# A change to a kernel

A Trainium2 kernel in raw Bass. Each change is traced through the code before it is run; then its result is given, and at the end why.

## The inputs

From the reference program:

~~~python
kernel_name = 'mk_sandwich_d2_jaxref_r8_50a198'
~~~

The reference program's inputs, by name, type and shape:

~~~text
L0_attn_x: float32 [16, 256, 128]
L0_attn_Wq: float32 [128, 128]
L0_attn_Wk: float32 [128, 128]
L0_attn_Wv: float32 [128, 128]
L0_attn_Wo: float32 [128, 128]
L0_ffn_wqkv: float32 [2, 128, 1536]
L0_ffn_q_scale: float32 [2, 64]
L0_ffn_k_scale: float32 [2, 64]
L0_ffn_wo: float32 [2, 512, 128]
L0_ffn_ln_g: float32 [2, 128]
L0_ffn_ln_b: float32 [2, 128]
L0_ffn_w1: float32 [2, 128, 682]
L0_ffn_b1: float32 [2, 682]
L0_ffn_w2: float32 [2, 341, 128]
L0_ffn_b2: float32 [2, 128]
L1_attn_W_in: float32 [128, 512]
L1_attn_conv_w: float32 [256, 4]
L1_attn_conv_b: float32 [256]
L1_attn_W_x: float32 [256, 96]
L1_attn_W_dt: float32 [64, 256]
L1_attn_b_dt: float32 [256]
L1_attn_A_log: float32 [256, 16]
L1_attn_D: float32 [256]
L1_attn_W_out: float32 [256, 128]
L1_ffn_w_gate: int32 [384, 128]
L1_ffn_w_up: int32 [384, 128]
L1_ffn_w_down: int32 [128, 384]
~~~

## The kernel

This version passes the check below. Parts that the changes do not touch are left out, as marked.

~~~python
import numpy as np
from contextlib import ExitStack, contextmanager
import concourse.bass as bass
from concourse import mybir
F32 = mybir.dt.float32
I32 = mybir.dt.int32
F32R = mybir.dt.float32r
ALU = mybir.AluOpType
ACT = mybir.ActivationFunctionType
AX = mybir.AxisListType
P = 128
BATCH, SEQ, DIM = 16, 256, 128
TPB = SEQ // P
NT = BATCH * TPB
LN_EPS = 1e-5
LEN_SCALE = 2.0 ** 8
AH, ADK = 16, 8
AG = 4
DEPTH, FH, FD, WIN = 2, 8, 64, 64
INNER = FH * FD
HID = DIM * 4 * 2 // 3
HCH = [(0, 114), (114, 114), (228, 113)]
MASKED = 1e30
DIN, NST, DTR, NCONV = 256, 16, 64, 4
CH = DIN // P
HID1 = 384
def shape_constants():
# ... lines 28 to 36 left out
    cosr, sinr = np.tile(cos, (AH, 1)), np.tile(sin * sign, (AH, 1))
# ... lines 38 to 71 left out
def flat(ap):
    return ap.rearrange("p a c -> p (a c)")
def build(nc, d, out, stop=99):
    ctx = ExitStack()
    names = {}
    def sb(name, shape, dt=F32):
        return ctx.enter_context(nc.sbuf_tensor(name, shape, dt))
    stage_semaphores = []
    def sem(name):
        stage_semaphores[-1].append(nc.alloc_semaphore(name=name))
        return stage_semaphores[-1][-1]
    @contextmanager
    def stage():
        stage_semaphores.append([])
        yield
        nc.clear_and_free_semaphores(stage_semaphores.pop())
        nc.all_engine_barrier()
    with ctx:
        X = sb("X", [P, NT, DIM])
        Z = sb("Z", [P, NT, DIM])
        Y = sb("Y", [P, NT, DIM])
        STAT = sb("STAT", [P, NT, 6])
        RSTD = sb("RSTD", [P, NT])
        NMR = sb("NMR", [P, NT])
        EPS = sb("EPS", [P, 2])
        ident = sb("ident", [P, P])
        ps = ctx.enter_context(nc.psum_tensor("ps", [P, 8, 512], F32))
        xv = d["x"].rearrange("b (t p) d -> p (b t) d", p=P)
        ov = out.rearrange("b (t p) d -> p (b t) d", p=P)
        x_in = nc.alloc_semaphore(name="x_in")
        passed = {}
        def wait_alone(e, semaphore, value):
            if e.engine not in passed:
                passed[e.engine] = nc.alloc_semaphore(name=f"passed_{len(passed)}")
            e.wait_ge(semaphore, value)
            e.sem_inc(passed[e.engine], 1)
# ... lines 108 to 110 left out
            def _(e):
                e.dma_start(X[:, :, :], xv).then_inc(x_in, 16)
                e.wait_ge(x_in, 16)
            @block.gpsimd
            def _(e):
                e.memset(ident[:, :], 0.0).then_inc(ident_zero, 1)
                e.memset(EPS[:, 0:1], LN_EPS)
                e.memset(EPS[:, 1:2], 1e-24)
                e.wait_ge(ident_zero, 1)
                e.affine_select(out=ident[:, :], in_=ident[:, :], compare_op=ALU.not_equal, fill=1.0,
                                base=0, pattern=[[-1, P]], channel_multiplier=1).then_inc(ident_made, 1)
        def norm_stats(tag, src, count):
# ... lines 123 to 125 left out
            with nc.Block() as block:
                @block.vector
                def _(e):
                    if count:
                        with e.Fori(0, NT // 4) as i:
                            for t in range(4):
                                e.bn_stats(STAT[:, bass.ds(i * 4 + t, 1), :].rearrange("p a c -> p (a c)"),
                                           src[:, bass.ds(i * 4 + t, 1), :].rearrange("p a c -> p (a c)")).then_inc(s_link, 1)
                        e.wait_ge(s_link, NT)
                    base = NT if count else 0
                    e.tensor_tensor(tmp, STAT[:, :, 1], STAT[:, :, 4], ALU.subtract).then_inc(s_link, 1)
# ... lines 137 to 145 left out
                def _(e):
                    e.preload_act_table_set("natural_log_exp_and_others")
                    e.wait_ge(s_sum, 1)
                    e.activation(sq, tmp, ACT.Ln, scale=1.0 / DIM, bias=EPS[:, 0:1]).then_inc(s_rstd, 1)
                    e.wait_ge(s_rstd, 1)
                    e.activation(RSTD[:, :], sq, ACT.Exp, scale=-0.5).then_inc(s_rstd, 1)
# ... lines 152 to 157 left out
                def _(e):
                    with e.Fori(0, NT // 4) as i:
                        for t in range(4):
                            k = bass.ds(i * 4 + t, 1)
                            e.activation(Z[:, k, :].rearrange("p a c -> p (a c)"), Z[:, k, :].rearrange("p a c -> p (a c)"),
                                         ACT.Identity, scale=RSTD[:, k], bias=NMR[:, k]).then_inc(s_t, 1)
                @block.vector
                def _(e):
                    with e.Fori(0, NT // 4) as i:
                        e.wait_ge(s_t, i * 4 + 4)
                        k = bass.ds(i * 4, 4)
                        e.tensor_tensor(X[:, k, :], X[:, k, :], Z[:, k, :], ALU.add).then_inc(s_x, 1)
        def store():
            s_out = sem("stored")
            with nc.Block() as block:
                @block.sync
                def _(e):
                    e.dma_start(ov, X[:, :, :]).then_inc(s_out, 16)
                    e.wait_ge(s_out, 16)
        def attention():
            with ExitStack() as c:
                def tb(name, shape, dt=F32):
                    return c.enter_context(nc.sbuf_tensor(name, shape, dt))
                W = tb("a_w", [P, 6, P])
# ... lines 182 to 189 left out
                QK = tb("a_qk", [P, 2, SEQ])
                QKh, QKl = tb("a_qk_high", [P, 2, SEQ], F32R), tb("a_qk_low", [P, 2, SEQ], F32R)
                QKX = tb("a_qkx", [P, 2, 4, 2, SEQ], F32R)
                VM = tb("a_VM", [P, 2, TPB, AG, AG, 32])
                NSB = NPT = 4
                SBS = tb("a_scores", [P, NSB, 2, SEQ])
                PR = tb("a_probs", [P, NSB, 2, SEQ])
                PT = tb("a_probsT", [P, NPT, 2, TPB, P])
                MN = tb("a_min", [P, 2, 32])
                RS = tb("a_rsum", [P, SEQ])
                OT = tb("a_oT", [P, SEQ])
# ... lines 201 to 203 left out
                S = {n: sem("a_" + n) for n in names}
                pairs = [(qt, r, sp) for qt in range(TPB) for r in range(AG) for sp in range(2)]
                NPAIR, NQUAD = len(pairs), len(pairs) // 2
                SBANK, TBANK, OBANK, XBANK = 0, 2, 4, 6
                def past(e, semaphore, value):
                    if not (isinstance(value, int) and value <= 0):
                        e.wait_ge(semaphore, value)
                def sequences(prepare, attend, finish):
                    def both(i, u, before, ahead):
                        for step in range(NPAIR):
                            attend(i, u, step, before)
                            if ahead is not None:
                                prepare(ahead, 1 - u, step)
                    for step in range(NPAIR):
                        prepare(0, 0, step)
                    both(0, 0, None, 1)
                    return both
                def run(e, prepare, attend, finish):
                    both = sequences(prepare, attend, finish)
                    with e.Fori(0, BATCH // 2 - 1) as k:
                        both(2 * k + 1, 1, 2 * k, 2 * k + 2)
                        both(2 * k + 2, 0, 2 * k + 1, 2 * k + 3)
                    both(BATCH - 1, 1, BATCH - 2, None)
                    for step in range(NPAIR):
                        finish(BATCH - 1, 1, step)
                with nc.Block() as block:
                    @block.sync
                    def _(e):
                        for n, name in enumerate(["wq", "wqr", "wk", "wkr", "wv", "wo0"]):
                            e.dma_start(W[:, n, :], d[name]).then_inc(S["w_in"], 16)
                        e.dma_start(rope[:, :, :], d["rope"]).then_inc(S["w_in"], 16)
                        e.dma_start(dist[:, :, :], d["dist"]).then_inc(S["w_in"], 16)
                        e.dma_start(onesm[:, :, :], d["onesmask"]).then_inc(S["w_in"], 16)
                        e.dma_start(copies_in[:, :, :, :], d["copies"]).then_inc(S["w_in"], 16)
                        e.wait_ge(S["w_in"], 160)
                    @block.gpsimd
                    def _(e):
                        e.memset(VM[:, :, :, :, :, :], 0.0).then_inc(S["vm_zero"], 1)
                        def halves(i):
                            past(e, S["low_ready"], i)
                            past(e, S["x_psum"], i * 4)
                            for n, s in enumerate(("rot_q", "rot_k")):
                                e.wait_ge(S[s], i + 1)
                                e.tensor_tensor(QK[:, n, :], rot[:, n, 0, :], rot[:, n, 1, :], ALU.add).then_inc(S["qk_ready"], 1)
                            e.wait_ge(S["high_ready"], i + 1)
                            e.tensor_tensor(QKl[:, :, :].rearrange("p a t -> p (a t)"), QK[:, :, :].rearrange("p a t -> p (a t)"),
                                            QKh[:, :, :].bitcast(F32).rearrange("p a t -> p (a t)"), ALU.subtract).then_inc(S["low_ready"], 1)
# ... lines 251 to 254 left out
                    def _(e):
                        e.wait_ge(S["vm_zero"], 1)
                        def prepare(i, u, step):
# ... lines 258 to 271 left out
                            if step == 7:
                                e.wait_ge(S["qk_ready"], i * 2 + 2)
                                past(e, S["x_psum"], i * 4)
                                e.activation(QKh[:, :, :], QK[:, :, :], ACT.Copy).then_inc(S["high_ready"], 1)
                            if step in (10, 12, 14, 15):
# ... lines 277 to 279 left out
                                e.activation(QKX[:, u, s, :, :].rearrange("p a t -> p (a t)"), ps[:, XBANK + s % 2, :], ACT.Copy)\
                                 .then_inc(S["x_ready"], 1)
                        def evac(i, p):
                            if p % 2:
                                e.wait_ge(S["pT_psum"], i * NPAIR + p + 1)
                                past(e, S["pv_done"], i * NQUAD + p // 2 - 1)
                                e.activation(PT[:, p % NPT, :, :, :].rearrange("p a b c -> p (a b c)"), ps[:, TBANK + p % 2, :],
                                             ACT.Copy).then_inc(S["pT_odd"], 1)
                        def finish(i, u, step):
                            if step < 2:
                                evac(i, NPAIR - 2 + step)
                            if step == 10:
                                wait_alone(e, S["z_psum"], i + 1)
                                e.activation(flat(Z[:, bass.ds(i * TPB, TPB), :]), ps[:, OBANK + u, 0:SEQ], ACT.Copy)\
                                 .then_inc(S["z_ready"], 1)
                        def attend(i, u, p, before):
                            past(e, S["pT_psum"], i * NPAIR + p - NSB + 1)
                            for a in range(2):
                                e.wait_ge(S["s_moved"], i * 2 * NPAIR + 2 * p + a + 1)
                                e.activation(PR[:, p % NSB, a, :], SBS[:, p % NSB, a, :], ACT.Exp, scale=-1.0,
                                             bias=MN[:, u, 2 * p + a:2 * p + a + 1]).then_inc(S["p_ready"], 1)
                            if p >= 2:
                                evac(i, p - 2)
                            if before is not None:
                                finish(before, 1 - u, p)
                        run(e, prepare, attend, finish)
                    @block.vector
                    def _(e):
                        e.wait_ge(S["w_in"], 160)
                        e.tensor_copy(copies[:, :, :, :], copies_in[:, :, :, :]).then_inc(S["copies_ready"], 1)
                        def prepare(i, u, step):
                            if step == 1:
                                e.wait_ge(S["xT_psum"], i + 1)
                                past(e, S["v_psum"], i)
                                e.tensor_copy(xT[:, :], ps[:, XBANK, 0:SEQ]).then_inc(S["xT_ready"], 1)
                            for at, n, ready, psum in ((3, 0, "rot_q", "q_psum"), (4, 1, "rot_k", "k_psum")):
                                if step == at:
                                    e.wait_ge(S[psum], i + 1)
                                    past(e, S["qk_ready"], i * 2)
                                    e.tensor_tensor(rot[:, n, :, :].rearrange("p a t -> p (a t)"), ps[:, XBANK + 1 - n, :],
                                                    rope[:, 2 * n:2 * n + 2, :].rearrange("p a t -> p (a t)"), ALU.mult).then_inc(S[ready], 1)
                        def evac(i, p):
                            if p % 2 == 0:
                                e.wait_ge(S["pT_psum"], i * NPAIR + p + 1)
                                past(e, S["pv_done"], i * NQUAD + p // 2 - 1)
                                e.tensor_copy(PT[:, p % NPT, :, :, :].rearrange("p a b c -> p (a b c)"), ps[:, TBANK + p % 2, :])\
                                 .then_inc(S["pT_even"], 1)
                        def finish(i, u, step):
                            if step < 2:
                                evac(i, NPAIR - 2 + step)
                            if step == 5:
                                e.wait_ge(S["pv_done"], (i + 1) * NQUAD)
                                e.reciprocal(RS[:, :], ps[:, OBANK + u, SEQ:2 * SEQ]).then_inc(S["rs_ready"], 1)
                                e.wait_ge(S["rs_ready"], i + 1)
# ... lines 334 to 340 left out
                        def attend(i, u, p, before):
                            qt, r, sp = pairs[p]
                            if not (isinstance(i, int) and i == 0 and p < NSB):
                                wait_alone(e, S["p_ready"], i * 2 * NPAIR + 2 * (p - NSB) + 2)
                            wait_alone(e, S["s_psum"], i * NPAIR + p + 1)
# ... lines 346 to 350 left out
                            if p >= 2:
                                evac(i, p - 2)
                            if before is not None:
                                finish(before, 1 - u, p)
                        run(e, prepare, attend, finish)
                    @block.tensor
                    def _(e):
                        e.wait_ge(S["w_in"], 160)
                        e.wait_ge(S["copies_ready"], 1)
                        def prepare(i, u, step):
# ... lines 361 to 380 left out
                            if step in (8, 10, 12, 14):
# ... lines 382 to 393 left out
                                ins.then_inc(S["x_psum"], 1)
                        def turn(i, p):
                            if p % 2:
                                past(e, S["pT_odd"], i * NQUAD + p // 2)
                            else:
                                past(e, S["pT_even"], i * NQUAD + p // 2)
                            e.wait_ge(S["p_ready"], i * 2 * NPAIR + 2 * p + 2)
                            for a in range(2):
                                for kb in range(TPB):
                                    at = (a * TPB + kb) * P
                                    ins = e.transpose(ps[:, TBANK + p % 2, at:at + P], PR[:, p % NSB, a, kb * P:(kb + 1) * P], ident[:, :])
                            ins.then_inc(S["pT_psum"], 1)
                        def weigh(i, u, k):
                            qt, r, _ = pairs[2 * k]
                            e.wait_ge(S["pT_even"], i * NQUAD + k + 1)
# ... lines 409 to 412 left out
                            for kb in range(TPB):
                                for what in range(2):
                                    for g in range(AG):
# ... lines 416 to 418 left out
                                        ins = e.matmul(ps[o, OBANK + u, at:at + P], w, PT[:, (2 * k + g // 2) % NPT, g % 2, kb, :],
                                                       start=(k == 0 and kb == 0 and what == 0), stop=(k == NQUAD - 1 and kb == TPB - 1),
                                                       skip_group_check=True)
                            ins.then_inc(S["pv_done"], 1)
                        def finish(i, u, step):
                            if step < 2:
                                turn(i, NPAIR - 2 + step)
                            if step in (1, 3):
                                weigh(i, u, NQUAD - 2 + step // 2)
                            if step == 9:
                                e.wait_ge(S["oT_ready"], i + 1)
                                for t in range(TPB):
                                    ins = e.matmul(ps[:, OBANK + u, t * P:(t + 1) * P], OT[:, t * P:(t + 1) * P], W[:, 5, :], start=True, stop=True)
                                ins.then_inc(S["z_psum"], 1)
                        def attend(i, u, p, before):
# ... lines 434 to 442 left out
                            if p >= 2:
                                turn(i, p - 2)
                            if p >= 5 and p % 2:
                                weigh(i, u, (p - 5) // 2)
                            if before is not None:
                                finish(before, 1 - u, p)
                        run(e, prepare, attend, finish)
        def make_y():
            y_made = sem("y_made")
            with nc.Block() as block:
                @block.scalar
                def _(e):
                    with e.Fori(0, NT // 4) as i:
                        for t in range(4):
                            k = bass.ds(i * 4 + t, 1)
                            e.activation(flat(Y[:, k, :]), flat(X[:, k, :]), ACT.Identity, scale=RSTD[:, k],
                                         bias=NMR[:, k]).then_inc(y_made, 1)
        def window_attention(l):
            c = ExitStack()
            with c:
                def tb(name, shape, dt=F32):
                    return c.enter_context(nc.sbuf_tensor(name + str(l), shape, dt))
                NC = INNER // P
# ... lines 466 to 469 left out
                SQ = tb("w_sq", [P, 2 * INNER])
                SS, RN = tb("w_ss", [P, 2, 2 * FH]), tb("w_rn", [P, 2, 2 * FH])
                QK = tb("w_qk", [P, 2 * INNER])
                RC, RSN = tb("w_rc", [P, 2 * INNER]), tb("w_rs", [P, 2, 2 * INNER])
                V = tb("w_v", [P, 4, INNER])
                QT, KT = tb("w_qT", [P, 2, NC, P]), tb("w_kT", [P, 2, NC, SEQ])
                SBS, PR = tb("w_scores", [P, 4, 2, 192]), tb("w_probs", [P, 4, 2, SEQ])
                PT = tb("w_probsT", [P, 4, 2, TPB, P])
                MN, SM = tb("w_min", [P, 4, 4, 2]), tb("w_sum", [P, 4, 4, 2])
                OT = tb("w_oT", [P, 2, NC, P])
                names = ("w_in zeroed tables yg_ready yT_psum hT_ready qk_psum v_psum sq_ready sum_ready ss_ready ln_ready rn_ready "
                         "v_ready qk_ready rs_ready rc_ready r_ready rT_psum rT_ready s_psum s_moved p_ready ri_ready n_ready pT_psum "
                         "pT_even pT_odd pv_done oT_ready o_psum y_ready").split()
                S = {n: sem(f"w{l}_{n}") for n in names}
                KEYS = [P, 192]
                SBANK, TBANK, OBANK, QBANK, YBANK, VBANK = 0, 2, 4, 5, 6, 7
                STEPS = 4
                def heads(s):
                    return [4 * (s // 2) + 2 * x + s % 2 for x in range(2)]
                def past(e, semaphore, value, alone=False):
                    if not (isinstance(value, int) and value <= 0):
                        (wait_alone if alone else lambda e, s, v: e.wait_ge(s, v))(e, semaphore, value)
                def run(e, step):
                    def steps(T, m):
                        for s in range(STEPS):
                            def pair(lag, f):
                                back, sp = divmod(s - lag, STEPS)
                                if not isinstance(T, int) or 0 <= T + back < NT:
                                    f(T + back, (m + back) % 4, sp)
                            def prep(at, f):
                                if (s - at) % STEPS == 0:
                                    ahead = 2 + (s - at) // STEPS
                                    if not isinstance(T, int) or 0 <= T + ahead < NT:
                                        f(T + ahead, (m + ahead) % 4)
                            step(pair, prep)
                    for T in range(-3, 4):
                        steps(T, T % 4)
                    with e.Fori(1, NT // 4 - 1) as k:
                        for m in range(4):
                            steps(4 * k + m, m)
                    for T in range(NT - 4, NT + 3):
                        steps(T, T % 4)
                with nc.Block() as block:
                    @block.sync
                    def _(e):
                        e.dma_start(wqkv[:, :], d["wqkv"][l]).then_inc(S["w_in"], 16)
                        e.dma_start(wo[:, :, :], d["wo"][l].rearrange("(c p) n -> p c n", p=P)).then_inc(S["w_in"], 16)
                        e.dma_start(xpos[:, :, :, :], d["xpos"]).then_inc(S["w_in"], 16)
                        e.dma_start(wmask[:, :, :], d["wmask"]).then_inc(S["w_in"], 16)
                        for n, name in enumerate(("qs", "ks")):
                            row = d[name][l:l + 1, :]
                            e.dma_start(scl[:, 2 * n, :], row.to_broadcast([P, FD])).then_inc(S["w_in"], 16)
                            for x in range(2):
# ... lines 523 to 527 left out
                    def _(e):
# ... lines 529 to 534 left out
                        def sines(T, m, n):
                            past(e, S["rT_psum"], 2 * (T - 1))
                            e.wait_ge(S["qk_ready"], 2 * T + n + 1)
                            src = QK[:, n * INNER:(n + 1) * INNER].rearrange("p (h x c) -> p h x c", h=FH, x=2)
                            dst = RSN[:, m % 2, n * INNER:(n + 1) * INNER].rearrange("p (h x c) -> p h x c", h=FH, x=2)
                            tab = xpos[:, m % TPB, 2 * n + 1, :].rearrange("p (x c) -> p x c", x=2)
                            for x in range(2):
                                e.tensor_tensor(dst[:, :, x, :], src[:, :, 1 - x, :],
                                                tab[:, x, :].unsqueeze(1).to_broadcast([P, FH, FD // 2]), ALU.mult)\
                                 .then_inc(S["rs_ready"], 1)
                        def divide(T, m, s):
                            t = m % TPB
                            n, to = KEYS[t], 0 if t == 0 else WIN
                            wait_alone(e, S["ri_ready"], T * STEPS + s + 1)
                            for x in range(2):
                                pr = PR[:, s, x, to:to + n]
                                e.tensor_scalar(pr, pr, SM[:, m, s, x:x + 1], 1.0, ALU.mult, ALU.mult).then_inc(S["n_ready"], 1)
                        def step(pair, prep):
                            pair(2, divide)
                            prep(4, lambda T, m: sines(T, m, 0))
                            prep(5, lambda T, m: sines(T, m, 1))
                        run(e, step)
                    @block.scalar
                    def _(e):
                        e.preload_act_table_set("natural_log_exp_and_others")
                        e.wait_ge(S["zeroed"], 2)
                        def stream(T, m):
                            past(e, S["yT_psum"], T - 1, alone=True)
                            e.activation(yg[:, m % 2, :], flat(Y[:, bass.ds(T, 1), :]), ACT.Copy).then_inc(S["yg_ready"], 1)
                        def squares(T, m):
                            past(e, S["ss_ready"], T)
                            for n in range(2):
                                e.wait_ge(S["qk_psum"], 2 * T + n + 1)
                                e.activation(SQ[:, n * INNER:(n + 1) * INNER], ps[:, QBANK + n, :], ACT.Square).then_inc(S["sq_ready"], 1)
                        def roots(T, m):
                            rn = RN[:, m % 2, :]
                            e.wait_ge(S["ss_ready"], T + 1)
                            e.activation(rn, SS[:, m % 2, :], ACT.Ln, scale=LEN_SCALE ** 2).then_inc(S["ln_ready"], 1)
                            e.wait_ge(S["ln_ready"], T + 1)
                            e.activation(rn, rn, ACT.Exp, scale=-0.5).then_inc(S["rn_ready"], 1)
                        def values(T, m):
                            e.wait_ge(S["v_psum"], T + 1)
                            e.activation(V[:, m, :], ps[:, VBANK, :], ACT.Copy).then_inc(S["v_ready"], 1)
                        def queries(T, m):
                            e.wait_ge(S["rT_psum"], 2 * T + 1)
                            e.activation(QT[:, m % 2, :, :], ps[:, VBANK, :].rearrange("p (c q) -> p c q", q=P), ACT.Copy)\
                             .then_inc(S["rT_ready"], 1)
                        def keys(T, m):
                            e.wait_ge(S["rT_psum"], 2 * T + 2)
                            e.activation(KT[:, m // 2, :, m % 2 * P:(m % 2 + 1) * P], ps[:, VBANK, :].rearrange("p (c q) -> p c q", q=P),
                                         ACT.Copy).then_inc(S["rT_ready"], 1)
                        def exps(T, m, s):
                            t = m % TPB
                            n, to = KEYS[t], 0 if t == 0 else WIN
                            past(e, S["pT_psum"], T * STEPS + s - 3)
                            for x in range(2):
                                e.wait_ge(S["s_moved"], (T * STEPS + s) * 2 + x + 1)
                                e.activation(PR[:, s, x, to:to + n], SBS[:, s, x, 0:n], ACT.Exp, scale=-1.0,
                                             bias=MN[:, m, s, x:x + 1], accum_out=SM[:, m, s, x:x + 1]).then_inc(S["p_ready"], 1)
                        def evac(T, m, s):
                            if s % 2 == 1:
                                t = m % TPB
                                e.wait_ge(S["pT_psum"], T * STEPS + s + 1)
                                past(e, S["pv_done"], (T - 1) * 2 + s // 2 + 1)
                                e.activation(PT[:, s, :, 0:t + 1, :], ps[:, TBANK + 1, 0:2 * (t + 1) * P]
                                             .rearrange("p (a k q) -> p a k q", a=2, q=P), ACT.Copy).then_inc(S["pT_odd"], 1)
                        def out_copy(T, m, s):
                            if s % 2 == 1:
                                b = s // 2
                                past(e, S["o_psum"], T - 1)
                                e.wait_ge(S["pv_done"], 2 * T + b + 1)
                                e.activation(OT[:, m % 2, 2 * b:2 * b + 2, :],
                                             ps[:, OBANK, 2 * b * P:(2 * b + 2) * P].rearrange("p (c q) -> p c q", q=P), ACT.Copy)\
                                 .then_inc(S["oT_ready"], 1)
                        def step(pair, prep):
                            prep(4, roots)
                            pair(4, evac)
                            prep(5, values)
                            pair(5, out_copy)
                            pair(1, exps)
                            prep(2, squares)
                            prep(-1, stream)
                            prep(6, queries)
                            prep(7, keys)
                        run(e, step)
                    @block.vector
                    def _(e):
                        e.wait_ge(S["tables"], TPB)
                        e.wait_ge(S["zeroed"], 2)
                        def shift(T, m):
                            t, yT = m % TPB, ps[:, YBANK, 0:P]
                            past(e, S["v_psum"], T)
                            e.wait_ge(S["yT_psum"], T + 1)
                            e.tensor_copy(hT[0:64, t * P:(t + 1) * P], yT[0:64, :]).then_inc(S["hT_ready"], 1)
                            e.tensor_copy(hT[64:128, t * P + 1:(t + 1) * P + 1], yT[64:128, :]).then_inc(S["hT_ready"], 1)
                        def lengths(T, m):
                            ss = SS[:, m % 2, :]
                            e.wait_ge(S["sq_ready"], 2 * T + 2)
                            e.tensor_reduce(ss, SQ[:, :].rearrange("p (h c) -> p h c", c=FD), AX.X, ALU.add).then_inc(S["sum_ready"], 1)
                            e.wait_ge(S["sum_ready"], T + 1)
                            e.tensor_scalar(ss, ss, 1e-24, None, ALU.max).then_inc(S["ss_ready"], 1)
                        def norm(T, m):
                            e.wait_ge(S["rn_ready"], T + 1)
                            past(e, S["rs_ready"], 4 * T)
                            for n in range(2):
                                e.tensor_tensor(QK[:, n * INNER:(n + 1) * INNER].rearrange("p (h c) -> p h c", c=FD),
                                                ps[:, QBANK + n, :].rearrange("p (h c) -> p h c", c=FD),
                                                RN[:, m % 2, n * FH:(n + 1) * FH].unsqueeze(2).to_broadcast([P, FH, FD]), ALU.mult)\
                                 .then_inc(S["qk_ready"], 1)
                        def cosines(T, m):
                            for n in range(2):
                                e.wait_ge(S["qk_ready"], 2 * T + n + 1)
                                e.tensor_tensor(RC[:, n * INNER:(n + 1) * INNER].rearrange("p (h c) -> p h c", c=FD),
                                                QK[:, n * INNER:(n + 1) * INNER].rearrange("p (h c) -> p h c", c=FD),
                                                xpos[:, m % TPB, 2 * n, :].unsqueeze(1).to_broadcast([P, FH, FD]), ALU.mult)\
                                 .then_inc(S["rc_ready"], 1)
                        def rotate(T, m):
                            e.wait_ge(S["rc_ready"], 2 * T + 2)
                            e.wait_ge(S["rs_ready"], 4 * T + 4)
                            e.tensor_tensor(RSN[:, m % 2, :], RC[:, :], RSN[:, m % 2, :], ALU.add).then_inc(S["r_ready"], 1)
                        def move(T, m, s):
                            t = m % TPB
                            n = KEYS[t]
                            past(e, S["p_ready"], (T - 1) * STEPS * 2 + 2 * s + 2)
                            wait_alone(e, S["s_psum"], T * STEPS + s + 1)
                            for x in range(2):
                                e.tensor_tensor_reduce(SBS[:, s, x, 0:n], ps[:, SBANK + s % 2, x * 192:x * 192 + n], wmask[:, t, 0:n],
                                                       1.0, 3.0e38, ALU.add, ALU.min, accum_out=MN[:, m, s, x:x + 1])\
                                 .then_inc(S["s_moved"], 1)
                        def invert(T, m, s):
                            e.wait_ge(S["p_ready"], (T * STEPS + s) * 2 + 2)
                            e.reciprocal(SM[:, m, s, :], SM[:, m, s, :]).then_inc(S["ri_ready"], 1)
                        def evac(T, m, s):
                            if s % 2 == 0:
                                t = m % TPB
                                e.wait_ge(S["pT_psum"], T * STEPS + s + 1)
                                past(e, S["pv_done"], (T - 1) * 2 + s // 2 + 1)
                                e.tensor_copy(PT[:, s, :, 0:t + 1, :], ps[:, TBANK, 0:2 * (t + 1) * P]
                                              .rearrange("p (a k q) -> p a k q", a=2, q=P)).then_inc(S["pT_even"], 1)
                        def residual(T, m, s):
                            if s == STEPS - 1:
                                e.wait_ge(S["o_psum"], T + 1)
                                r = bass.ds(T, 1)
                                e.tensor_tensor(flat(Y[:, r, :]), ps[:, QBANK, 0:P], flat(Y[:, r, :]), ALU.add).then_inc(S["y_ready"], 1)
                        def step(pair, prep):
                            pair(7, residual)
                            prep(6, rotate)
                            prep(4, norm)
                            pair(4, evac)
                            pair(1, move)
                            pair(2, invert)
                            prep(1, shift)
                            prep(3, lengths)
                            prep(4, cosines)
                        run(e, step)
                    @block.tensor
                    def _(e):
                        e.wait_ge(S["w_in"], 160)
                        def turn_stream(T, m):
                            e.wait_ge(S["yg_ready"], T + 1)
                            past(e, S["qk_ready"], 2 * T)
                            e.transpose(ps[:, YBANK, 0:P], yg[:, m % 2, :], ident[:, :]).then_inc(S["yT_psum"], 1)
                        def project(T, m, n):
                            at = m % TPB * P
                            return e.matmul(ps[:, QBANK + n, :], hT[:, at:at + P], wqkv[:, n * INNER:(n + 1) * INNER], start=True, stop=True)
                        def project_qk(T, m):
                            e.wait_ge(S["hT_ready"], 2 * T + 2)
                            past(e, S["y_ready"], T - 3)
                            for n in range(2):
                                project(T, m, n).then_inc(S["qk_psum"], 1)
                        def project_v(T, m):
                            past(e, S["rT_ready"], 2 * T)
                            project(T, m, 2).then_inc(S["v_psum"], 1)
                        def turn_rotated(T, m, n):
                            e.wait_ge(S["r_ready"], T + 1)
                            if n == 0:
                                e.wait_ge(S["v_ready"], T + 1)
                            else:
                                e.wait_ge(S["rT_ready"], 2 * T + 1)
                            for c4 in range(NC):
                                ins = e.transpose(ps[:, VBANK, c4 * P:(c4 + 1) * P],
                                                  RSN[:, m % 2, n * INNER + c4 * P:n * INNER + (c4 + 1) * P], ident[:, :])
                            ins.then_inc(S["rT_psum"], 1)
                        def scores(T, m, s):
                            t, a = m % TPB, s % 2
                            if s == 0:
                                e.wait_ge(S["rT_ready"], 2 * T + 2)
                            past(e, S["s_moved"], (T * STEPS + s - 1) * 2)
                            r, n, k0 = slice(64 * a, 64 * a + 64), KEYS[t], 0 if t == 0 else t * P - WIN
                            for x in range(2):
                                ins = e.matmul(ps[:, SBANK + s % 2, x * 192:x * 192 + n], QT[r, m % 2, 2 * (s // 2) + x, :],
                                               KT[r, m // 2, 2 * (s // 2) + x, k0:k0 + n], start=True, stop=True)
                            ins.then_inc(S["s_psum"], 1)
                        def taken(T, s):
                            past(e, S["pT_odd"] if s % 2 else S["pT_even"], 2 * T + s // 2 + 1)
                        def turn(T, m, s):
                            t = m % TPB
                            taken(T + (s - 2) // STEPS, (s - 2) % STEPS)
                            e.wait_ge(S["n_ready"], (T * STEPS + s) * 2 + 2)
                            for x in range(2):
                                for kb in range(t + 1):
                                    at = (x * (t + 1) + kb) * P
                                    ins = e.transpose(ps[:, TBANK + s % 2, at:at + P], PR[:, s, x, kb * P:(kb + 1) * P], ident[:, :])
                            ins.then_inc(S["pT_psum"], 1)
                        def weigh(T, m, s):
                            if s % 2 == 0:
                                return
# ... lines 742 to 745 left out
                            for x in range(2):
                                for kb in reversed(range(t + 1)):
                                    r = slice(0 if kb == t else WIN, P)
                                    for a in range(2):
                                        h = heads(2 * b + a)[x]
                                        ins = e.matmul(ps[64 * a:64 * a + 64, OBANK, (2 * b + x) * P:(2 * b + x + 1) * P],
                                                       V[r, (m - t + kb) % 4, h * FD:(h + 1) * FD], PT[r, 2 * b + a, x, kb, :],
                                                       start=(kb == t), stop=(kb == 0))
                            ins.then_inc(S["pv_done"], 1)
                        def out_project(T, m, s):
                            if s == STEPS - 1:
                                e.wait_ge(S["oT_ready"], 2 * T + 2)
                                if not isinstance(T, int) or T + 4 <= NT:
                                    e.wait_ge(S["qk_ready"], 2 * (T + 4))
                                for c4 in range(NC):
                                    ins = e.matmul(ps[:, QBANK, 0:P], OT[:, m % 2, c4, :], wo[:, c4, :], start=(c4 == 0), stop=(c4 == NC - 1))
                                ins.then_inc(S["o_psum"], 1)
                        def step(pair, prep):
                            pair(6, out_project)
                            prep(1, turn_stream)
                            pair(3, turn)
                            pair(5, weigh)
                            prep(2, project_qk)
                            prep(4, project_v)
                            prep(6, lambda T, m: turn_rotated(T, m, 0))
                            prep(7, lambda T, m: turn_rotated(T, m, 1))
                            pair(0, scores)
                        run(e, step)
        def gelu_ffn(l):
            c = ExitStack()
            with c:
                def tb(name, shape, dt=F32):
                    return c.enter_context(nc.sbuf_tensor(name + str(l), shape, dt))
                G, TG = 2, 2 * TPB
                NG = BATCH // G
# ... lines 781 to 785 left out
                HN = tb("g_hn", [P, BATCH, SEQ])
                yg, hT = tb("g_yg", [P, TG, DIM]), tb("g_hT", [P, G, SEQ])
                HC, SQ, RT = tb("g_hc", [P, G * SEQ]), tb("g_sq", [P, G * SEQ]), tb("g_rt", [P, G * SEQ])
                GL, HG = tb("g_gl", [114, 3, G * SEQ]), tb("g_hg", [114, 3, G * SEQ])
                names = ("w_in zeroed w1_scaled b1_psum b1_ready yg_ready yT_psum hT_ready hc_psum hc_ready sq_ready var_psum ln_ready rt_ready "
                         "hn_ready a_psum g_psum gl_ready hg_ready o_psum y_ready").split()
                S = {n: sem(f"g{l}_{n}") for n in names}
                with nc.Block() as block:
                    @block.sync
                    def _(e):
                        e.dma_start(W1[:, :], d["w1"][l]).then_inc(S["w_in"], 16)
                        for n, (o, m) in enumerate(HCH):
                            e.dma_start(W2[0:m, n, :], d["w2b"][l, o:o + m, :]).then_inc(S["w_in"], 16)
                            for x in range(2):
                                e.dma_start(B1[0:m, x, n:n + 1], d["b1"][l, x * HID + o:x * HID + o + m].unsqueeze(1)).then_inc(S["w_in"], 16)
                        e.dma_start(W2[113:114, 2, :], d["w2b"][l, HID:HID + 1, :]).then_inc(S["w_in"], 16)
                        e.dma_start(lgb[:, 0:1], d["lg"][l].unsqueeze(1)).then_inc(S["w_in"], 16)
                        e.dma_start(lgb[:, 1:2], d["lb"][l].unsqueeze(1)).then_inc(S["w_in"], 16)
                        e.dma_start(center[:, :], d["center"]).then_inc(S["w_in"], 16)
                        e.wait_ge(S["w_in"], 14 * 16)
                    @block.gpsimd
                    def _(e):
                        e.memset(hT[:, :, 0:1], 0.0).then_inc(S["zeroed"], 1)
                        e.memset(mean[:, :], 1.0 / DIM).then_inc(S["zeroed"], 1)
                        e.memset(HG[:, :, :], 1.0).then_inc(S["zeroed"], 1)
# ... lines 811 to 829 left out
                    def _(e):
# ... lines 831 to 847 left out
                        with e.Fori(0, NG) as i:
# ... lines 849 to 855 left out
                            k = bass.ds(i * TG, TG)
                            e.tensor_tensor(flat(Y[:, k, :]), ps[:, 6, :], flat(Y[:, k, :]), ALU.add).then_inc(S["y_ready"], 1)
                    @block.tensor
                    def _(e):
# ... lines 860 to 878 left out
                        with e.Fori(0, NG) as i:
# ... lines 880 to 886 left out
                            e.wait_ge(S["hg_ready"], i * 3 + 3)
                            e.wait_ge(S["y_ready"], i)
                            for t in range(TG):
                                for n, (o, m) in enumerate(HCH):
# ... lines 891 to 894 left out
        def state_space():
            c = ExitStack()
            with c:
                def tb(name, shape, dt=F32):
                    return c.enter_context(nc.sbuf_tensor(name, shape, dt))
                G, TG = 2, 2 * TPB
                NG = BATCH // G
                T = G * SEQ
# ... lines 903 to 905 left out
                A, D = tb("m_A", [P, CH, NST]), tb("m_D", [P, CH])
                U = tb("m_u", [P, CH, BATCH, SEQ])
                ZS = tb("m_z", [P, CH, BATCH, SEQ])
                DT = tb("m_dt", [P, CH, BATCH, SEQ])
                BC = tb("m_bc", [2 * NST, BATCH, SEQ])
                names = ("w_in xn_ready xT_psum xT_ready in_psum xb_ready z_ready tap conv_ready u_ready dbl_psum dl_ready bc_ready "
                         "dt_psum dt_ready padded").split()
                S = {n: sem("m_" + n) for n in names}
                c1 = ExitStack()
                with c1:
                    xn, xT = c1.enter_context(nc.sbuf_tensor("m_xn", [P, TG, P], F32)), c1.enter_context(nc.sbuf_tensor("m_xT", [P, T], F32))
                    XB = c1.enter_context(nc.sbuf_tensor("m_xb", [P, CH, G, SEQ + NCONV - 1], F32))
                    CV = c1.enter_context(nc.sbuf_tensor("m_cv", [P, CH, G, SEQ], F32))
                    DL = c1.enter_context(nc.sbuf_tensor("m_dl", [DTR, T], F32))
                    with nc.Block() as block:
                        @block.sync
                        def _(e):
                            e.dma_start(Win[:, :], d["w_in"]).then_inc(S["w_in"], 16)
                            e.dma_start(Wx[:, :, :], d["w_x"].rearrange("(c p) n -> p c n", p=P)).then_inc(S["w_in"], 16)
                            e.dma_start(Wdt[:, :], d["w_dt"]).then_inc(S["w_in"], 16)
                            e.dma_start(Wout[:, :, :], d["w_out"].rearrange("(c p) n -> p c n", p=P)).then_inc(S["w_in"], 16)
                            e.dma_start(cw[:, :, :], d["conv_w"].rearrange("(c p) n -> p c n", p=P)).then_inc(S["w_in"], 16)
                            e.dma_start(A[:, :, :], d["a_log"].rearrange("(c p) n -> p c n", p=P)).then_inc(S["w_in"], 16)
                            for tile, name in ((cb, "conv_b"), (bdt, "b_dt"), (D, "d_skip")):
                                e.dma_start(tile[:, :], d[name]).then_inc(S["w_in"], 16)
                            e.wait_ge(S["w_in"], 144)
                        @block.gpsimd
                        def _(e):
                            e.memset(XB[:, :, :, 0:NCONV - 1], 0.0).then_inc(S["padded"], 1)
# ... lines 935 to 1005 left out
                NQ = 4
                PIECES = [(q, ch) for q in range(NST // NQ) for ch in range(CH)]
                NPC, NBUF = len(PIECES), 2
                sel = tb("m_sel", [2 * NST, 2 * NST, P])
                BB = tb("m_bb", [P, NQ, SEQ])
                DA = tb("m_da", [P, NBUF, NQ, SEQ])
                DU = tb("m_du", [P, CH, SEQ])
                GT = tb("m_gt", [P, CH, SEQ])
                HB = Y[:, :, :].rearrange("p t d -> p (t d)").rearrange("p (k n s) -> p k n s", n=NQ, s=SEQ)
                NH = 4
                SPN = 1024
                names2 = ("sel_in a_ready zeroed abs exp ln dt_ready du_ready b_psum c_psum bb_ready da_ready dbx_ready h_ready hc_ready hc_used "
                          "skip_ready g_ready o_psum z_ready stat").split()
                R = {n: sem("s_" + n) for n in names2}
# ... lines 1020 to 1022 left out
                    def _(e):
                        e.dma_start(sel[:, :, :], d["select"]).then_inc(R["sel_in"], 16)
                        e.wait_ge(R["sel_in"], 16)
# ... lines 1026 to 1144 left out
        def silu_ffn():
            c = ExitStack()
            with c:
                def tb(name, shape, dt=F32):
                    return c.enter_context(nc.sbuf_tensor(name, shape, dt))
                G, TG = 2, 2 * TPB
                NG, NCH, T = BATCH // G, HID1 // P, G * SEQ
                WI = tb("f_wi", [P, 3, HID1], I32)
                W = tb("f_w", [P, 3, HID1])
                xn, xT = tb("f_xn", [P, TG, P]), tb("f_xT", [P, T])
                SG, H = tb("f_sg", [P, NCH, T]), tb("f_h", [P, NCH, T])
                names = "w_in w_float w_ready xn_ready xT_psum xT_ready g_psum u_psum sg_ready h_ready o_psum z_ready stat".split()
                S = {n: sem("f_" + n) for n in names}
                with nc.Block() as block:
                    @block.sync
                    def _(e):
                        e.dma_start(WI[:, 0, :], d["wg"]).then_inc(S["w_in"], 16)
                        e.dma_start(WI[:, 1, :], d["wu"]).then_inc(S["w_in"], 16)
                        e.dma_start(WI[:, 2, :].rearrange("p (c n) -> p c n", c=NCH), d["wd"].rearrange("(c p) n -> p c n", p=P))\
                         .then_inc(S["w_in"], 16)
                        e.wait_ge(S["w_in"], 48)
# ... lines 1166 to 1251 left out
CONST = ["rope", "dist", "headmask", "onesmask", "xpos", "wmask"]
def kernel(**inputs):
# ... lines 1254 to 1274 left out
    for name, a in feed.items():
        a = _np.ascontiguousarray(a)
        arrays["in_" + name] = a
        aps[name] = nc.dram_tensor("in_" + name, a.shape, _mybir.dt.from_np(a.dtype), kind="ExternalInput").ap()
    y = nc.dram_tensor("out_x", (BATCH, SEQ, DIM), _mybir.dt.float32, kind="ExternalOutput").ap()
# ... lines 1280 to 1283 left out
~~~

## The check

Each version is built for the chip and then run in the instruction-level simulator with its race detector on. The run must end, and the outputs must be finite and agree with the reference within bounds. A version can fail by a data race, a semaphore race, a deadlock, NaN or inf, wrong values, a read of memory that it has not written, or a refusal by the build. The simulator fills memory that was never written with NaN and refuses most reads of bytes that still belong to an earlier tile.

## Change 1, to the kernel above

~~~diff
--- before.py
+++ after.py
@@ -507,7 +507,7 @@
                     with e.Fori(1, NT // 4 - 1) as k:
                         for m in range(4):
                             steps(4 * k + m, m)
-                    for T in range(NT - 4, NT + 3):
+                    for T in range(NT - 4, NT + 4):
                         steps(T, T % 4)
                 with nc.Block() as block:
                     @block.sync
@@ -608,9 +608,9 @@
                                  .then_inc(S["oT_ready"], 1)
                         def step(pair, prep):
                             prep(4, roots)
-                            pair(4, evac)
+                            pair(5, evac)
                             prep(5, values)
-                            pair(5, out_copy)
+                            pair(7, out_copy)
                             pair(1, exps)
                             prep(2, squares)
                             prep(-1, stream)
@@ -677,10 +677,10 @@
                                 r = bass.ds(T, 1)
                                 e.tensor_tensor(flat(Y[:, r, :]), ps[:, QBANK, 0:P], flat(Y[:, r, :]), ALU.add).then_inc(S["y_ready"], 1)
                         def step(pair, prep):
-                            pair(7, residual)
+                            pair(11, residual)
                             prep(6, rotate)
                             prep(4, norm)
-                            pair(4, evac)
+                            pair(5, evac)
                             pair(1, move)
                             pair(2, invert)
                             prep(1, shift)
@@ -699,7 +699,7 @@
                             return e.matmul(ps[:, QBANK + n, :], hT[:, at:at + P], wqkv[:, n * INNER:(n + 1) * INNER], start=True, stop=True)
                         def project_qk(T, m):
                             e.wait_ge(S["hT_ready"], 2 * T + 2)
-                            past(e, S["y_ready"], T - 3)
+                            past(e, S["y_ready"], T - 4)
                             for n in range(2):
                                 project(T, m, n).then_inc(S["qk_psum"], 1)
                         def project_v(T, m):
@@ -755,16 +755,16 @@
                         def out_project(T, m, s):
                             if s == STEPS - 1:
                                 e.wait_ge(S["oT_ready"], 2 * T + 2)
-                                if not isinstance(T, int) or T + 4 <= NT:
-                                    e.wait_ge(S["qk_ready"], 2 * (T + 4))
+                                if not isinstance(T, int) or T + 5 <= NT:
+                                    e.wait_ge(S["qk_ready"], 2 * (T + 5))
                                 for c4 in range(NC):
                                     ins = e.matmul(ps[:, QBANK, 0:P], OT[:, m % 2, c4, :], wo[:, c4, :], start=(c4 == 0), stop=(c4 == NC - 1))
                                 ins.then_inc(S["o_psum"], 1)
                         def step(pair, prep):
-                            pair(6, out_project)
+                            pair(10, out_project)
                             prep(1, turn_stream)
-                            pair(3, turn)
-                            pair(5, weigh)
+                            pair(4, turn)
+                            pair(6, weigh)
                             prep(2, project_qk)
                             prep(4, project_v)
                             prep(6, lambda T, m: turn_rotated(T, m, 0))
~~~

### Trace

1. The hunks, in order.
 - `run`: the last static loop gains one trip, T = NT+3 (NT = 32). It touches every engine's step list.
 - scalar `step`: `evac` lag 4→5 (PT, bank TBANK+1 = 3); `out_copy` lag 5→7 (OT, bank OBANK = 4).
 - vector `step`: `residual` lag 7→11 (Y, bank QBANK = 5); `evac` lag 4→5 (PT, bank 2).
 - `project_qk`: `y_ready` wait T-3→T-4 (banks 5 and 6).
 - `out_project`: `qk_ready` wait 2(T+4)→2(T+5), with the matching guard (bank 5).
 - tensor `step`: `out_project` 6→10, `turn` 3→4 (PR, banks 2/3), `weigh` 5→6 (V, PT, bank 4).

2. A common clock is needed. Let g = 4T + s. `pair(lag, f)` handles p = 4T'+s' at g = p + lag. `prep(at, f)` handles tile T' at g = 4T' - 8 + at, since `ahead = 2 + (s - at) // STEPS`. Example: `prep(4, project_v)` at T=2, s=0 gives ahead 2, so tile 4 at g = 8·1 + 0 = 4·4 - 4 = 12 once the loop is at T=3. Checking T=3, s=0: (0-4)//4 = -1, ahead = 1, tile 4, g = 12. The second reading is right: T=2 would give tile 3 at g = 8.

3. Loop ends. Does every late piece run? `residual` of tile 31 is p = 127, g = 138, which is T = 34, s = 2; the loop now ends at T = 35. The `0 <= T + back < NT` guard drops the rest. In the Fori, T runs 4..27; with lag 11 and s = 0, back = -3, so the smallest tile is 1, and the largest ahead is 3, tile 30. All are in range.

4. PR and the transposes. `exps` of p at g = p+1 has `past(e, S["pT_psum"], T * STEPS + s - 3)`, so turn(p-4) is done; that turn runs at PE g = p. No cycle, and the four slots hold. turn(p) at p+4 needs `n_ready` from divide(p) at p+2. `taken` needs evac(p-2) at p+3. These close on the printed waits.

5. PT. evac(p) at p+5 waits for `pT_psum` p+1 (turn at p+4) and `pv_done` (T-1)*2 + s//2 + 1. That weigh runs at 4T+2b+3, against evac at 4T+2b+5 or later. Reuse of the four PT slots is held by the semaphore.

6. OT. out_copy(T) writes `OT[:, m % 2, ...]` after `past(e, S["o_psum"], T - 1)`, so out_project(T-2), at g = 4T+5, has read it. out_copy runs at 4T+8 and 4T+10. Ordered, with no cycle.

7. Bank 5 in steady state. out_project(T) runs at 4T+13, project_qk(T+4) at 4T+10, project_qk(T+5) at 4T+14. The wait `qk_ready` ≥ 2(T+5) says norm of tiles 0..T+4 has read banks 5 and 6; norm follows squares through `rn_ready`, `ss_ready`, `sq_ready`. project_qk(T+5) waits `y_ready` ≥ T+1, so residual(T) has read. For T = 0: wait 10, then project_qk(5) waits 1. The constants moved together and agree. residual(T) sits at 4T+14, the same g as the project_qk that waits for it, but first in the vector step, so no cycle.

8. V. It has four slots: `tb("w_v", [P, 4, INNER])`. Writer: `values` does `e.wait_ge(S["v_psum"], T + 1)` then an ACTIVATE into `V[:, m, :]`. Reader: `weigh` with `V[r, (m - t + kb) % 4, ...]`, so an odd tile (t = 1) also reads the previous even tile through kb = 0. `values` has no wait on `pv_done`; is the slot reuse still protected?
 Tile 0's slot is read last by weigh of tile 1, b = 1, p = 7. Tile 4 rewrites slot 0.
 Before: weigh(p=7) at g = 12 on PE, and project_v(4) at g = 12, with `pair(5, weigh)` listed before `prep(4, project_v)`. The v_psum increment therefore came after the weigh in PE order; the Trainium skill states that matmuls start and complete in program order. That was the protection.
 After: weigh(p=7) is at g = 13, project_v(4) still at g = 12. `v_psum` reaches 5 before the weigh is issued.

9. Does another wait on the scalar queue hold values(4) back? It is `prep(5)`, g = 13. Up to there scalar has waited for `pv_done` through out_copy at p = 5, g = 12: weigh of tile 1, b = 0, count 3. The needed count is 4. At g = 13, before `values`, stand `roots` (not due) and `evac` of p = 8, even, so skipped on this engine. `evac` of p = 7 at g = 12 waits for `pv_done` ≥ (1-1)*2+1+1 = 2, tile 0's. `exps` at g = 12 or earlier waits only for turns and moves. project_v(4) itself waits `rT_ready` ≥ 8, which is scalar's own keys(3) at g = 11. Nothing orders the write of V slot 0 after the matmuls of weigh(1, b=1) that read V slot 0, partitions 64..127. Lines 742 to 745 of `weigh` are left out, but they can only delay the reader; they cannot delay `values`. The same gap recurs for every even tile up to tile 28.

10. Could the two happen to be ordered the other way, weigh always after values? Whatever `weigh` waits for there would then make it read tile 4's data: wrong either way. On the printed lines it is an unordered read and write of SBUF.

11. Bank 5 at the tail. For T = 31 out_project has no `qk_ready` wait (36 > 32). Its chain is `oT_ready` ≥ 64: out_copy at ACT g = 134, weigh at 133, vector evac(126) at 131. residual(30) reads bank 5 at vector g = 134, after that evac. No project_qk remains to wait on `y_ready`. Formerly evac(126), at g = 130, followed residual(30) in the vector step of the same g, and gave the order. Now a TensorE write and a VectorE read of the same bank are unordered, which the Trainium skill calls a collision rather than a stall. This is a second race, much later.

12. Weighing. The rewaited constants, OT, PT and PR close. V slot reuse fails from tile 4 on, as early as the fourth loop trip, on every schedule unordered; the tail bank conflict comes later. Wrong values may also follow, but the race detector is expected to speak first. Forecast: a data race on V between values(4) and weigh(1, b=1).

Verdict before the run: it fails with a data race (chance of passing: 3 in 100).

### Result

The version failed with a data race.

~~~text
RaceCondition: Single-core race (core 0)
WRITE(w_v0) without proper synchronization with prior op READ(w_v0) which is PE instruction #4130, but this WRITE is only synchronized with PE instructions through #4118.
Prior Instruction I-6080 :  PE Matmult out=[dt.float32@ps_set+2304:[[4096, 64], [1, 128]]] in=[dt.float32@w_probsT0_set+132096:[[2048, 64], [1, 128]], dt.float32@w_v0_set+131328:[[2048, 64], [1, 64]]] start_tensor_calc=False stop_tensor_calc=True tile_size=(64, 64) tile_position=(64, 0) 
Current Instruction I-4264 : ACT Activation wait:S[w0_v_psum]>=5 out=[dt.float32@w_v0_set:[[2048, 128], [1, 512]]] in=[dt.float32@ps_set+3584:[[4096, 128], [1, 512]], 0, 1, 0] func=ActivationFunctionType.Copy  update:S[w0_v_ready]++1
~~~

## Trying a fix

Steps 8 and 9 found it: `S[w0_v_psum]>=5` is `values(4)`, whose ACT write to `w_v0` passes the PE Matmult read at +131328, partitions 64 on. `values` must wait for `pv_done` 2(T-2). Step 11's bank 5 gap, also open for `residual(29)`, needs a tail `y_ready` wait.

~~~diff
--- before.py
+++ after.py
@@ -574,4 +574,5 @@
                             e.activation(rn, rn, ACT.Exp, scale=-0.5).then_inc(S["rn_ready"], 1)
                         def values(T, m):
+                            past(e, S["pv_done"], 2 * (T - 2))
                             e.wait_ge(S["v_psum"], T + 1)
                             e.activation(V[:, m, :], ps[:, VBANK, :], ACT.Copy).then_inc(S["v_ready"], 1)
@@ -758,4 +759,6 @@
                                 if not isinstance(T, int) or T + 5 <= NT:
                                     e.wait_ge(S["qk_ready"], 2 * (T + 5))
+                                else:
+                                    e.wait_ge(S["y_ready"], T)
                                 for c4 in range(NC):
                                     ins = e.matmul(ps[:, QBANK, 0:P], OT[:, m % 2, c4, :], wo[:, c4, :], start=(c4 == 0), stop=(c4 == NC - 1))
~~~

`values(4)` waits for `pv_done` 4, the weigh of tile 1, b = 1, at PE g = 13; that weigh needs only earlier scalar steps, so no cycle appears. From T = 28 on, `out_project` waits until `residual(T-1)` has read bank 5, and that residual needs only `out_project(T-1)`. Both counts are reached. The left-out lines of `weigh` remain the main risk, since `out_copy` now follows the odd `evac`. A pass is likely. Chance of passing: 86 in 100.

The patched version passed the check.

The run confirms that both waits together build, end and pass; it tests neither hunk alone, and the patched version was not run on a chip. The patch cures the fault on `V` and keeps the new lags. For odd tiles 2(T-3) would do, so they wait for the weigh of one tile more than they need. That the weigh "needs only earlier scalar steps" was a guess at `weigh`'s left-out lines, on which bank 4's order against `out_copy` also rests.

## Why change 1 failed

The deciding rule, from the message, is that the write must be synchronized with the prior read: a wait covers only what stands ahead of the counted increment. In the passing kernel `pair(5, weigh)` stood ahead of `prep(4, project_v)` in the same step, and the matmuls' program order made the `v_psum` wait cover the weigh.

Results on a chip could go wrong too: the Trainium skill's architecture overview calls unsynchronized access by parallel engines a real hazard.

The trace in hindsight. Steps 8 and 9 decided it.

Step 2: "gives ahead 2" is false; it is 2 + (0-4)//4 = 1, as the same step then corrects. Its "8·1 + 0" is 8, not 12.
Step 9: "every even tile up to tile 28" is false; the overwriter is T+4 ≤ 31, so the slots of the even tiles 0 to 26 are hit.
Step 12: "fourth loop trip" is false; `range(-3, 4)` makes T = 3 the seventh.

Step 11's tail conflict in bank 5 is reported by no run, and its chain rests partly on left-out `weigh` lines. In the patched version `e.wait_ge(S["y_ready"], T)` orders residual(30) before out_project(31), and residual(29) before out_project(30).

To carry over. When lags in a software pipeline shift, list each reused slot whose writer has no wait on its reader, and check whether the reader is still issued ahead of the increment that the writer does wait for.
